# A change to a kernel

A Trainium2 kernel in raw Bass. Each change is traced through the code before it is run; then its result is given, and at the end why.

## The inputs

From the reference program:

~~~python
kernel_name = 'mk_vit_tower_cls_d1_tok_img2048_r4_21a9fa'
~~~

The reference program's inputs, by name, type and shape:

~~~text
x: float32 [16, 256, 64, 2]
cls_tok: float32 [1, 1, 512]
L0_tok_log_dt: float32 [256]
L0_tok_B_ri: float32 [256, 64, 2]
L0_tok_inv_A_real: float32 [256, 64]
L0_tok_A_imag: float32 [256, 64]
L0_attn_W_in: float32 [512, 4640]
L0_attn_b_in: float32 [4640]
L0_attn_conv_w: float32 [2560, 4]
L0_attn_conv_b: float32 [2560]
L0_attn_A_log: float32 [32]
L0_attn_D_param: float32 [32]
L0_attn_dt_bias: float32 [32]
L0_attn_norm_w: float32 [2048]
L0_attn_W_out: float32 [2048, 512]
L0_attn_b_out: float32 [512]
L0_attn_mup_vector: float32 [4640]
L0_ffn_SU_ug: float32 [512]
L0_ffn_SU_dp: float32 [2048]
L0_ffn_Wscale_ug: float32 [4096]
L0_ffn_Wscale_dp: float32 [512]
L0_ffn_W_up: float32 [2048, 512]
L0_ffn_W_gate: float32 [2048, 512]
L0_ffn_W_down: float32 [512, 2048]
~~~

## The kernel

This version passes the check below. Parts that the changes do not touch are left out, as marked.

~~~python
from contextlib import ExitStack
import numpy as np
import concourse.bass as bass
from concourse import mybir
F32 = mybir.dt.float32
F16 = mybir.dt.float16
ALU = mybir.AluOpType
ACT = mybir.ActivationFunctionType
P = 128
NB = 16
NH = 256
NS = 64
D = 512
L = NH + 1
KT = D // P
HEADS = 32
HD = 64
GROUPS = 8
GH = HEADS // GROUPS
LC = 2 * L - P
SD = 32
DS = HEADS * HD
ZT = DS // P
CT = (DS + 2 * GROUPS * SD) // P
PT = ZT + CT
PROJ = 2 * DS + 2 * GROUPS * SD + HEADS
# ... lines 27 to 29 left out
UNITS = NB * GROUPS
# ... lines 31 to 35 left out
PIECE = KT * UCOLS
# ... lines 37 to 39 left out
class Link:
    def __init__(self, eng, sem):
        self.eng, self.sem, self.n = eng, sem, 0
    def __call__(self, ins):
        ins.then_inc(self.sem, 1)
# ... lines 45 to 53 left out
def peeled(eng, first, stop, body):
    body(first)
    with eng.Fori(first + 1, stop) as i:
        body(i)
def s4_phase(nc, t, scratch):
    with ExitStack() as ctx:
        def sb(name, shape, dt=F32):
            return ctx.enter_context(nc.sbuf_tensor(name, shape, dt))
        def sem(name):
            return ctx.enter_context(nc.semaphore(name))
# ... lines 64 to 109 left out
        def _(sp):
            sp.dma_start(cls[:, :], t["cls"]).then_inc(cls_in, 16)
            for dst, src in ((inv, t["inv_A_real"]), (aim, t["A_imag"]), (bre, t["B_re"]), (bim, t["B_im"])):
                for h in range(2):
                    sp.dma_start(dst[NS * h:NS * h + NS, :], src).then_inc(loaded, 16)
# ... lines 115 to 151 left out
        def _(dve):
            link = Link(dve, chain)
            TT, TS, STT = nc.vector.tensor_tensor, nc.vector.tensor_scalar, nc.vector.scalar_tensor_tensor
# ... lines 155 to 206 left out
            def form(i):
# ... lines 208 to 221 left out
                def sums(s, step):
                    n = 2 * i + s
                    src = bay
                    if step == 0 and not static(i):
                        dve.wait_ge(mm_done, n - 1)
                    dve.wait_ge(v_step, 3 * n + step + 1)
                    dve.wait_ge(pool_part, 2 * n + (2 if step == 1 else 1))
                    if step == 1:
                        TT(uu[:, s, :, :], src.rearrange("p (h n) -> p h n", h=HC), ut[:, s, :, :], ALU.add).then_inc(uv_ready, 1)
                        return
                    hh = slice(HH * (step // 2), HH * (step // 2) + HH)
                    TT(v[:, s, hh, :], src.rearrange("p (h l) -> p h l", h=HH), vt[:, s, hh, :], ALU.add).then_inc(uv_ready, 1)
                products(0, 0)
                sums(0, 0)
                products(0, 1)
                sums(0, 1)
                products(0, 2)
                sums(0, 2)
                products(1, 0)
                sums(1, 0)
                products(1, 1)
                sums(1, 1)
                products(1, 2)
                sums(1, 2)
# ... lines 246 to 288 left out
def prep_phase(nc, t, scratch, keep):
    with ExitStack() as ctx:
        def sb(name, shape, dt=F32):
            return ctx.enter_context(nc.sbuf_tensor(name, shape, dt))
        def sem(name):
            return ctx.enter_context(nc.semaphore(name))
        WC = P * PT // 4
        hb, xc, sq = sb("p_hb", [P, 4, KT, L]), sb("p_xc", [P, 2, KT, L]), sb("p_sq", [P, 2, KT, L])
        Q = 65
        sd, rs = sb("p_sd", [P, 2, Q]), sb("p_rs", [P, 2, Q])
# ... lines 299 to 305 left out
        nw = sb("p_nw", [P, ZT])
        eps = sb("p_eps", [P, 1])
# ... lines 308 to 367 left out
        def _(pe):
            ones = keep["ones_d"]
            def mean(i, g):
# ... lines 371 to 374 left out
                for k in range(KT):
                    last = nc.tensor.matmul(mean_ps[s][:, 0:L], ones[:, :], hb[:, g, k, :], start=k == 0, stop=k == KT - 1)
                last.then_inc(mean_done, 1)
            def var(n, s):
# ... lines 379 to 382 left out
                for k in range(KT):
                    for r in range(4):
                        last = nc.tensor.matmul(var_ps[s][32 * r:32 * r + 32, 0:Q], ones[:, 0:32],
# ... lines 386 to 432 left out
        def _(act):
            A = act.activation
            act.wait_ge(consts, 7)
            act.wait_ge(small_in, 64)
            A(wdt_hi[:, :, :], wdt[:, :, :], ACT.Identity, scale=W_SCALE).then_inc(setup_act, 1)
            act.wait_ge(setup, 1)
            A(vec[:, 2:3], vec[:, 2:3], ACT.Exp).then_inc(setup_act, 1)
            act.wait_ge(setup, 5)
            def square(n, s):
# ... lines 442 to 444 left out
                A(sq[:, s, :, :], xc[:, s, :, :], ACT.Square).then_inc(squared, 1)
            square(0, 0)
            def four(i):
                for g in range(4):
# ... lines 449 to 453 left out
                    A(sd[:, s, :], var_ps[s][:, 0:Q], ACT.Sqrt, bias=eps[:, 0:1]).then_inc(sd_done, 1)
                    if not (static(n) and n == 0):
                        act.wait_ge(lo_done, n)
                        act.dma_start(scratch["xn"][n - 1], xsp[:, 1 - s, :, :, :]).then_inc(x_out[1 - s], 16)
                    act.wait_ge(w_in[s], 16 * (2 * i + g // 2 + 1))
                    A(keep["w_hi"][:, i, g * WC:g * WC + WC], wst[:, s, :], ACT.Identity, scale=W_SCALE).then_inc(w_hi_done, 1)
                    act.wait_ge(o_in[s], 16 * (2 * i + g // 2 + 1))
                    A(keep["o_hi"][:, n, :], ost[:, s, :], ACT.Identity, scale=nws).then_inc(o_hi_done, 1)
# ... lines 462 to 466 left out
                    A(xsp[:, s, 0, :, :], xc[:, s, :, :], ACT.Identity).then_inc(hi_done, 1)
                    if not (g == 0 and static(i) and i == 0):
                        dt_evac(n - 1, (g - 1) % 2, (g - 1) % 4, i if g else i - 1)
            def dt_evac(n, s, g, i):
                act.wait_ge(dt_mm, n + 1)
                rows = slice(HEADS * g, HEADS * g + HEADS)
                A(dtr[rows, i, :], dt_ps[s][rows, 0:L], ACT.Identity, scale=vec[rows, 0:1],
                  bias=vec[rows, 1:2]).then_inc(dt_out, 1)
# ... lines 475 to 479 left out
            act.dma_start(scratch["xn"][NB - 1], xsp[:, 1, :, :, :]).then_inc(x_out[1], 16)
            dt_evac(NB - 1, 1, 3, 3)
            act.wait_ge(dt_out, NB)
            A(sq[:, 0, :, :], dtr[:, :, :], ACT.Abs).then_inc(soft_act, 1)
            act.wait_ge(soft_act, 1)
            A(sq[:, 1, :, :], sq[:, 0, :, :], ACT.Exp, scale=-1.0).then_inc(soft_act, 1)
            act.wait_ge(dt_ready, 2)
            A(keep["a"][:, :, 0:L], sq[:, 0, :, :], ACT.Exp).then_inc(soft_act, 1)
        @block.vector
        def _(dve):
            TT, TS, STT = nc.vector.tensor_tensor, nc.vector.tensor_scalar, nc.vector.scalar_tensor_tensor
# ... lines 491 to 507 left out
            def four(i):
                for g in range(4):
# ... lines 510 to 514 left out
                    nc.vector.reciprocal(rs[:, s, :], sd[:, s, :]).then_inc(rs_done, 1)
# ... lines 516 to 523 left out
                    cols = slice(g * WC, g * WC + WC)
                    STT(out=keep["w_lo"][:, i, cols], in0=wst[:, s, :], scalar=W_SCALE, in1=keep["w_hi"][:, i, cols],
# ... lines 526 to 560 left out
        def _(pool):
            nc.gpsimd.memset(keep["ones_d"][:, :], 1.0 / D).then_inc(consts, 1)
            nc.gpsimd.memset(eps[:, :], EPS).then_inc(consts, 1)
# ... lines 564 to 575 left out
class Mamba:
    BANKS = 3
    STEP = 48
    FIRST = (8, 14, 18, 22, 27, 31, 36, 38)
    LATER = (0, 6, 12, 17, 23, 28, 34, 37)
    OUT = {1: (0, (0,)), 2: (1, (0,)), 3: (0, (1,)), 4: (1, (1,)), 5: (2, (0, 1)), 6: (3, (0, 1))}
    @staticmethod
    def sums(b, g):
        return g % 2 == 1 and not (static(b) and b == 0 and g == 1)
    @staticmethod
    def settles(b, g):
        return g % 2 == 0 and not (static(b) and b == 0 and g < 4)
    @staticmethod
    def base(b, g):
        if static(b) and b == 0:
            return Mamba.FIRST[g]
        return 1 + Mamba.STEP * b + Mamba.LATER[g]
    @staticmethod
    def bank(b, g):
# ... lines 595 to 610 stand in the diff
    @staticmethod
    def z_units(g):
        return (1, 2) if g == 0 else (g + 2,) if g < 6 else ()
    @staticmethod
    def out(b, g):
        return 5 if g % 2 else 2 if g == 6 else 4
    @staticmethod
    def out_tile(b, g):
        return Mamba.OUT.get(g) if not (static(b) and b == 0) else None
    @staticmethod
    def added(b, j, half):
        return 6 * b + (j + 1 if j < 2 and half == 0 else j + 3)
    @staticmethod
    def splits(b, g):
        if g == GROUPS - 1:
            return 8 * b
        return 8 * (b - 1) + 2 + 2 * g if g < 3 and not (static(b) and b == 0) else None
    @staticmethod
    def pair(b, g):
        return 2 + 10 * b + g
def mamba_phase(nc, t, scratch, keep):
    with ExitStack() as ctx:
        def sb(name, shape, dt=F32):
            return ctx.enter_context(nc.sbuf_tensor(name, shape, dt))
        def sem(name):
            return ctx.enter_context(nc.semaphore("m_" + name))
        L1 = L - P
        PB = Mamba.BANKS
        xn = sb("m_xn", [P, 2, KT, L], F16)
        HT = KT // 2
        hb, h1 = sb("m_hb", [P, HT, L]), sb("m_h1", [P, HT, L])
        vb, vm = sb("m_vb", [P, PT]), sb("m_vm", [P, PT])
        cw, cb = sb("m_cw", [P, CT, 4]), sb("m_cb", [P, CT])
        sc3, bi3 = sb("m_sc3", [P, CT]), sb("m_bi3", [P, CT])
        dp, bo = sb("m_dp", [P, ZT]), sb("m_bo", [P, KT])
# ... lines 646 to 651 left out
        yg = sb("m_yg", [P, GROUPS, 2, L])
        sq = sb("m_sq", [P, 3, L])
        sd, rs = sb("m_sd", [P, L1]), sb("m_rs", [P, 2, L])
        yn_hi, yn_lo = sb("m_yn_hi", [P, ZT, L], F16), sb("m_yn_lo", [P, ZT, L], F16)
        tailp, tailw = sb("m_tailp", [P, 2, 4]), sb("m_tailw", [P, GROUPS, 2])
        tailx, tail_dt = sb("m_tailx", [P, 2]), sb("m_tail_dt", [P, HEADS])
        ones_g, ones = sb("m_ones_g", [P, 32]), sb("m_ones", [P, P])
        eps, silu_eps = sb("m_eps", [P, 1]), sb("m_silu_eps", [P, 1])
        rot_in, rot_mid = sb("m_rot_in", [P, 2, PIECE]), sb("m_rot_mid", [P, PIECE])
        ident = keep["ident"]
        pi = [ctx.enter_context(nc.psum_tensor(f"m_pi{i}", [P, 512], F32)) for i in range(PB)]
        ident_ps = ctx.enter_context(nc.psum_tensor("m_ident", [P, LC], F32))
        pt = ctx.enter_context(nc.psum_tensor("m_pt", [P, 2, 2 * P], F32))
        pg = ctx.enter_context(nc.psum_tensor("m_pg", [P, 512], F32))
        py = [ctx.enter_context(nc.psum_tensor(f"m_py{i}", [P, 512], F32)) for i in range(2)]
# ... lines 667 to 674 left out
        tile_full, tile_free = sem("tile_full"), sem("tile_free")
        transposed, cb_done, heads_done = sem("transposed"), sem("cb_done"), sem("heads_done")
# ... lines 677 to 680 left out
        tailp_done, tailw_done, tail_step = sem("tailp_done"), sem("tailw_done"), sem("tail_step")
# ... lines 682 to 692 left out
        def last_bank(end, j):
            return pi[(end + 1 + j) % PB] if j < 2 else py[j - 2]
        @block.sync
        def _(sp):
            sp.dma_start(xn[:, :, :, :], scratch["xn"][0]).then_inc(xn_in, 16)
            for dst, src in ((vb, "b_in"), (vm, "mup"), (cb, "conv_b"), (dp, "D"), (bo, "b_out")):
                sp.dma_start(dst[:, :], t[src]).then_inc(small_in, 16)
# ... lines 700 to 712 left out
            def store_h1(b, j, at=None):
                sp.wait_ge(h1_done, Mamba.added(b, j, 1) if at is None else at)
# ... lines 715 to 734 left out
            def broadcast_rs(b, k):
                count = 8 * b + (2 * k + 1)
                sp.wait_ge(normed, count)
                sp.wait_ge(rs_done, count)
                sp.dma_start(scratch["rs"], sd[0:P:32, :]).then_inc(rs_out, 16)
                sp.wait_ge(rs_out, 64 * b + 16 * (k + 1))
                rows = scratch["rs"].rearrange("(e h) n -> h e n", h=2)
                sp.dma_start(rs[:, :, 0:L1], rows[0].partition_broadcast(P)).then_inc(rs_in, 16)
                sp.dma_start(rs[:, :, L1:L], rows[1][:, 1:L1].partition_broadcast(P)).then_inc(rs_in, 16)
            def batch(b):
                for g in range(GROUPS):
                    u = 8 * b + g
                    if g == GROUPS - 1 and not last(b):
                        sp.wait_ge(tile_full, Mamba.base(b, g - 1) + 2)
                        sp.dma_start(xn[:, :, :, :], scratch["xn"][b + 1]).then_inc(xn_in, 16)
                    if not (last(b) and g >= GROUPS - 2):
                        sp.wait_ge(heads_done, u + 1)
                        if g < GROUPS - 2:
                            decays(u + 2, b, g + 2, g % 2)
                        else:
                            decays(u + 2, b + 1, g + 2 - GROUPS, g % 2)
                    if Mamba.sums(b, g):
                        broadcast_rs(b, Mamba.duo(0, g))
# ... lines 758 to 770 left out
                        store_piece(b, store_at[g])
                    for j in load_at.get(g, ()):
                        load_piece(b, j)
            batches(sp, batch)
            broadcast_rs(NB, -1)
            load_h(NB - 1, 0)
            load_h(NB - 1, 1)
            for j in range(KT):
                store_h1(NB - 1, j, 6 * (NB - 1) + j + 1)
                if j < 2:
                    load_h(NB - 1, j + 2, 0)
            store_piece(NB - 1, 2)
            for j in range(2):
                sp.wait_ge(h1_out[j], 16 * 2 * NB)
            for j in range(3):
# ... lines 786 to 812 stand in the diff
                if not (static(n) and n == 0):
                    pe.wait_ge(y_step, 2 * n)
                for q in range(2):
                    for hh in range(2):
                        h = 2 * q + hh
                        rows, cols = slice(HD * hh, HD * hh + HD), slice(HD * h, HD * h + HD)
# ... lines 819 to 825 stand in the diff
                    for h in range(2):
# ... lines 827 to 833 stand in the diff
                pe.wait_ge(tile_free, tile - PB + 1)
                cols = slice(j * P, j * P + P)
                split_mm(pi[q][:, 0:L], GROUPS * halves[0], GROUPS * halves[-1] + GROUPS, lambda k: keep["o_hi"][:, k, cols],
                         lambda k: keep["o_lo"][:, k, cols], lambda k: yn_hi[:, k, :], lambda k: yn_lo[:, k, :])
            pe.wait_ge(consts, 6)
            pe.wait_ge(xn_in, 16)
            project_bc(0, 0, 0)
            project_bc(0, 0, 1)
            project_x(4, 4 % PB, 0)
            project_z(6, 6 % PB, 0)
            def batch(b):
                for g in range(GROUPS):
                    u = 8 * b + g
                    tile, q = Mamba.base(b, g), Mamba.bank(b, g)
                    x, z, nt = Mamba.x(b, g), Mamba.z(b, g), Mamba.norm(b, g)
                    def transpose():
                        pe.wait_ge(activated, Mamba.pair(b, g) + 1)
                        if not (static(b) and b == 0 and g == 0):
                            pe.wait_ge(xt_done, u)
                        for m in range(2):
                            for j in range(2):
                                ins = nc.tensor.transpose(pt[:, m, j * P:j * P + P], xs[:, g % 4, j, m * P:m * P + P], ident[:, 0:P])
                        ins.then_inc(transposed, 1)
# ... lines 857 to 866 stand in the diff
                        nc.tensor.matmul(pg[:, 0:L], bs[of, g // 4, 0:P], cs[of, g // 4, :],
                                         start=True, stop=True, tile_position=(SD * (g % 4), 0))
                        nc.tensor.matmul(pg[:, L:L + L1], bs[of, g // 4, P:2 * P], cs[of, g // 4, P:L], start=True, stop=True,
                                         tile_position=(SD * (g % 4), 0)).then_inc(cb_done, 1)
                    if g == 0:
                        pe.wait_ge(activated, 10 * b + 2)
                        c_times_b()
                        transpose()
# ... lines 875 to 904 stand in the diff
                pe.wait_ge(lo_done, 8 * (NB - 1) + stop // 2)
                pe.wait_ge(hi_done, 8 * (NB - 1) + stop // 2)
                for j in range(KT):
                    cols = slice(j * P, j * P + P)
                    for k in range(first, stop):
                        for m, (w, x) in enumerate((("o_hi", yn_hi), ("o_hi", yn_lo), ("o_lo", yn_hi))):
                            ins = nc.tensor.matmul(last_bank(end, j)[:, 0:L], keep[w][:, k, cols], x[:, k, :],
                                                   start=k == 0 and m == 0, stop=k == ZT - 1 and m == 2)
                    if stop == ZT:
                        ins.then_inc(tile_full, 1)
        @block.scalar
        def _(act):
            A = act.activation
            def pair(tile, q, p, c, g_slot):
                for j in range(2):
                    act.wait_ge(tile_full, tile + j + 1)
                    ps = pi[(q + j) % PB][:, 0:L]
                    A(xb[:, g_slot, j, 3:L + 3], ps, ACT.Identity, scale=vm[:, ZT + c + j:ZT + c + j + 1],
                      bias=vb[:, ZT + c + j:ZT + c + j + 1])
                    A(acc[:, g_slot, j, :], ps, ACT.Identity, scale=sc3[:, c + j:c + j + 1],
                      bias=bi3[:, c + j:c + j + 1]).then_inc(tile_free, 1)
            def project_pair(tile, q, p, c, slot):
                if not (static(p) and p < 2):
                    act.wait_ge(activated, p - 1)
                pair(tile, q, p, c, slot)
            def silu_x(p, slot, b, g):
                act.wait_ge(convolved, 6 * p + 6)
                u = 8 * b + g
                if not (static(b) and b == 0 and g < 4):
                    act.wait_ge(gated, u - 3)
                A(xs[:, g % 4, :, :], acc[:, slot, :, :], ACT.Silu).then_inc(activated, 1)
            def silu_c(b):
                act.wait_ge(convolved, 6 * (10 * b) + 6)
                if not (static(b) and b == 0):
                    act.wait_ge(cb_done, 8 * b)
                A(cs[:, :, :], acc[:, 0, :, :], ACT.Silu).then_inc(activated, 1)
            def silu_b(b):
                act.wait_ge(convolved, 6 * (10 * b) + 12)
# ... lines 943 to 949 stand in the diff
                for j in range(2):
# ... lines 951 to 966 stand in the diff
            def square(n, s, norm_tile):
                act.wait_ge(gated, n + 1)
                if norm_tile is not None:
                    act.wait_ge(tile_full, norm_tile + 1)
                if s % 2:
                    act.wait_ge(sq_summed, n)
                A(sq[:, s % 2:s % 2 + 2, :], yg[:, s, :, :], ACT.Square).then_inc(squared, 1)
            def high(n, g):
                act.wait_ge(normed, n + 2)
                A(yn_hi[:, 2 * g:2 * g + 2, :], yg[:, g, :, :], ACT.Identity).then_inc(hi_done, 1)
            def second_half(tile, q, b, j):
                act.wait_ge(h1_done, Mamba.added(b, j, 0))
                act.wait_ge(tile_full, tile + 1)
                A(hb[:, j % 2, :], pi[q % PB][:, 0:L], ACT.Identity,
                  scale=1.0 / (X_SCALE * O_SCALE)).then_inc(tile_free, 1)
            def residual(tile, q, b, j, bank=None):
                if not (static(b) and b == 0 and j < 2):
                    act.wait_ge(h1_out[j % 2], 16 * (2 * b + j // 2))
                act.wait_ge(tile_full, tile + 1)
                A(h1[:, j % 2, :], (bank or pi[q % PB])[:, 0:L], ACT.Identity, scale=1.0 / (X_SCALE * O_SCALE),
                  bias=bo[:, j:j + 1]).then_inc(tile_free, 1)
            act.wait_ge(consts, 6)
            A(ident_ps[:, 0:L1], ident[:, :], ACT.Identity).then_inc(ident_there, 1)
            A(ident_ps[:, L:LC], ident[:, :], ACT.Identity).then_inc(ident_there, 1)
            act.wait_ge(setup, 5)
            pair_bc(0, 0, 0, 0)
            pair_bc(0, 0, 0, 1)
            silu_c(0)
            silu_b(0)
            pair_x(4, 4 % PB, 0, 0)
            silu_x(2, 0, 0, 0)
            gates(6, 6 % PB, 0, 0)
            def batch(b):
                for g in range(GROUPS):
                    u = 8 * b + g
                    tile, q = Mamba.base(b, g), Mamba.bank(b, g)
                    x, z, nt = Mamba.x(b, g), Mamba.z(b, g), Mamba.norm(b, g)
# ... lines 1004 to 1024 stand in the diff
                        if not first:
                            square(u - 1, (g - 1) % 8, pair_norm)
                        if out_tile is not None:
                            (residual if out_tile[1][0] == 0 else second_half)(
                                tile + Mamba.out(b, g), q + Mamba.out(b, g), b - 1, out_tile[0])
                    if split is not None:
# ... lines 1031 to 1041 stand in the diff
                residual(end + 1 + j, end + 1 + j, NB - 1, j, last_bank(end, j))
        @block.vector
        def _(dve):
            TT, TS, STT = nc.vector.tensor_tensor, nc.vector.tensor_scalar, nc.vector.scalar_tensor_tensor
            nc.vector.memset(ident_ps[:, L1:L], 0.0).then_inc(consts, 1)
            nc.vector.memset(xb[:, :, :, 0:3], 0.0).then_inc(consts, 1)
            nc.vector.memset(ones[:, :], 1.0).then_inc(consts, 1)
            nc.vector.memset(ones_g[:, :], float(GROUPS) / DS / X_SCALE ** 2).then_inc(consts, 1)
            nc.vector.memset(eps[:, :], EPS / X_SCALE ** 2).then_inc(consts, 1)
            nc.vector.memset(tailp[:, :, :], 0.0).then_inc(consts, 1)
            dve.wait_ge(small_in, 16 * 6)
            TT(vb[:, :], vb[:, :], vm[:, :], ALU.mult).then_inc(setup, 1)
            dve.wait_ge(setup, 1)
            TS(vm[:, :], vm[:, :], 1.0 / (X_SCALE * W_SCALE), None, ALU.mult).then_inc(setup, 1)
            dve.wait_ge(setup, 2)
            TT(sc3[:, :], vm[:, ZT:], cw[:, :, 3], ALU.mult).then_inc(setup, 1)
            TT(bi3[:, :], vb[:, ZT:], cw[:, :, 3], ALU.mult).then_inc(setup, 1)
            dve.wait_ge(setup, 4)
            TT(bi3[:, :], bi3[:, :], cb[:, :], ALU.add).then_inc(setup, 1)
            def convolve(p, slot, c, tile):
                dve.wait_ge(tile_free, tile + 2)
                for k in (2, 1, 0):
                    for j in range(2):
                        if k < 2:
                            dve.wait_ge(convolved, 6 * p + 2 * (1 - k) + j + 1)
                        STT(out=acc[:, slot, j, :], in0=xb[:, slot, j, k:k + L], scalar=cw[:, c + j, k:k + 1],
                            in1=acc[:, slot, j, :], op0=ALU.mult, op1=ALU.add).then_inc(convolved, 1)
            def tokens(n, s, b, g):
                dve.wait_ge(transposed, n + 1)
                if not (static(n) and n < 2):
                    dve.wait_ge(heads_done, n - 1)
# ... lines 1073 to 1075 left out
            def scan(n, s, count, first, stop):
                dve.wait_ge(dec_in[s], count)
                if not (static(n) and n < 2):
                    dve.wait_ge(heads_done, n - 1)
                for h in range(first, stop):
                    nc.vector.tensor_tensor_scan(dec[:, s, h, :], dec[:, s, h, :], ident_ps[:, :], 0.0,
                                                 ALU.mult, ALU.add).then_inc(scanned, 1)
            def weigh(n, s):
                dve.wait_ge(cb_done, n + 1)
                dve.wait_ge(scanned, 4 * n + 4)
                TT(dec[:, s, :, :], dec[:, s, :, :], bcast(pg[:, 0:LC], 1, GH), ALU.mult).then_inc(weighted, 1)
            def tail_products(b):
                dve.wait_ge(activated, 10 * b + 2)
                if not (static(b) and b == 0):
                    dve.wait_ge(cb_done, 8 * b)
                for r in range(4):
# ... lines 1092 to 1097 stand in the diff
                for hh in range(2):
                    rows = slice(HD * hh, HD * hh + HD)
                    dt = tail_dt[rows, :].rearrange("p (g q e) -> p g q e", q=2, e=2)[:, :, :, hh]
                    TT(tailw[rows, :, :], dt, bcast(pg[rows, 400:408], 2, 2), ALU.mult).then_inc(tailw_done, 1)
            def output(n, s, g):
                dve.wait_ge(heads_done, n + 1)
                if not (static(n) and n < 8):
                    dve.wait_ge(lo_done, n - 7)
                    dve.wait_ge(hi_done, n - 7)
                for j in range(2):
                    c = 2 * g + j
                    STT(out=yg[:, s, j, :], in0=xs[:, g % 4, j, :], scalar=dp[:, c:c + 1], in1=py[j][:, 0:L],
                        op0=ALU.mult, op1=ALU.add).then_inc(y_step, 1)
            def invert(w, tile):
                dve.wait_ge(tile_free, tile + 1)
                nc.vector.reciprocal(sd[:, :], sd[:, :]).then_inc(rs_done, 2)
            dve.wait_ge(consts, 6)
            convolve(0, 0, ZT + 2, 0)
            convolve(1, 1, ZT, 2)
            convolve(2, 0, 0, 4)
            tail_products(0)
            dve.wait_ge(ident_there, 2)
            scan(0, 0, 16, 0, GH)
            def batch(b):
                for g in range(GROUPS):
                    u = 8 * b + g
                    tokens(u, g % 2, b, g)
                    weigh(u, g % 2)
                    tile, nt = Mamba.base(b, g), Mamba.norm(b, g)
                    follows, count = not (last(b) and g == GROUPS - 1), 16 * (4 * b + (g + 1) // 2 + 1)
                    if follows:
                        scan(u + 1, (g + 1) % 2, count, 0, 2)
                    if g < GROUPS - 1:
# ... lines 1131 to 1138 stand in the diff
                        invert(Mamba.duo(b, g), tile + nt)
                    if g == 0:
                        tail_weights(b)
                    output(u, g % 8, g % 8)
# ... lines 1143 to 1149 stand in the diff
            def gate(n, s, g, b1):
                pool.wait_ge(tailw_done, 2 * b1)
                pool.wait_ge(y_step, 2 * n + 2)
                if not (static(n) and n == 0):
                    pool.wait_ge(tail_step, 2 * n)
                TT(tailx[:, :], xs[:, g % 4, :, L - 1], tailw[:, g, :], ALU.mult).then_inc(tail_step, 1)
                pool.wait_ge(tail_step, 2 * n + 1)
                TT(yg[:, s, :, L - 1], yg[:, s, :, L - 1], tailx[:, :], ALU.add).then_inc(tail_step, 1)
                pool.wait_ge(tail_step, 2 * n + 2)
                TT(yg[:, s, :, :], yg[:, s, :, :], zs[:, g % 4, :, :], ALU.mult).then_inc(gated, 1)
            nc.gpsimd.memset(rs[:, :, :], 0.0).then_inc(normed, 1)
            def normalise(n, s, w):
                pool.wait_ge(rs_in, 32 * w + 32)
                pool.wait_ge(squared, n + 1)
                TT(yg[:, s, :, :], yg[:, s, :, :], bcast(rs[:, s % 2, :], 1, 2), ALU.mult).then_inc(normed, 1)
            def sum_squares(n, e):
# ... lines 1166 to 1171 left out
            def add_residual(b, j, tile, half=1):
                pool.wait_ge(tile_free, tile + 1)
# ... lines 1174 to 1178 left out
            def sum_tiles(b, j, tiles, before):
# ... lines 1180 to 1183 left out
                for level in range(tiles.bit_length() - 1):
                    src, dst = (x.rearrange("p (a two b) -> p a two b", two=2, b=(1 << level) * PIECE // tiles)
                                for x in (bufs[level % 2], bufs[1 - level % 2]))
                    TT(dst[:, :, 0, :], src[:, :, 0, :], src[:, :, 1, :], ALU.add).then_inc(piece_step, 1)
                    TT(dst[:, :, 1, :], src[:, :, 0, :], src[:, :, 1, :], ALU.subtract).then_inc(piece_step, 1)
                    before += 2
                    pool.wait_ge(piece_step, 16 * b + before)
            def batch(b):
                for g in range(GROUPS):
                    u = 8 * b + g
                    if not (static(b) and b == 0 and g == 0):
                        gate(u - 1, (g - 1) % 8, (g - 1) % 8, b if g == 0 else b + 1)
                    if not (static(b) and b == 0 and g == 0):
                        sum_squares(u - 1, (g - 1) % 2)
                    if Mamba.settles(b, g):
                        w = Mamba.duo(b, g - 1)
                        normalise(u - 4, (g - 4) % 8, w)
                        normalise(u - 3, (g - 3) % 8, w)
                    split = Mamba.splits(b, g)
                    if split is not None:
                        for e in range(2):
                            low(split + e, (2 + 2 * g) % 8 + e if g < 3 else e)
                    if g in (3, 5, 7) and not (last(b) and g == 7):
                        sum_tiles(b, g // 2 - 1, (IT, KT, KT)[g // 2 - 1], (0, 8, 12)[g // 2 - 1])
                    out_tile = Mamba.out_tile(b, g)
# ... lines 1209 to 1215 stand in the diff
                if g == 6:
                    sum_tiles(NB - 1, 2, KT, 12)
                if g in (4, 6):
                    for e in range(2):
                        normalise(UNITS - 8 + g + e, g + e, (UNITS - 8 + g) // 2)
                low(UNITS - 8 + g, g)
            for j in range(KT):
                add_residual(NB - 1, j, end + 1 + j, 0)
def ffn_phase(nc, t, scratch, keep, ffn, out):
    with ExitStack() as ctx:
        def sb(name, shape, dt=F32):
            return ctx.enter_context(nc.sbuf_tensor(name, shape, dt))
        def sem(name):
            return ctx.enter_context(nc.semaphore("f_" + name))
        h1 = sb("f_h1", [P, 2, KT, L])
        xc, sq = sb("f_xc", [P, KT, L]), sb("f_sq", [P, KT, L])
        sd, rs = sb("f_sd", [P, L]), sb("f_rs", [P, L])
# ... lines 1233 to 1238 left out
        eps = sb("f_eps", [P, 1])
# ... lines 1240 to 1247 left out
        pd = [ctx.enter_context(nc.psum_tensor(f"f_pd{i}", [P, 512], F32)) for i in range(2)]
# ... lines 1249 to 1269 left out
        x_hi, x_lo = sem("x_hi"), sem("x_lo")
# ... lines 1271 to 1286 left out
        def _(sp):
            sp.dma_start(had[:, :], t["hadamard"]).then_inc(had_in, 16)
            for n, (kind, c) in enumerate(turns):
# ... lines 1290 to 1293 left out
                if n == 0:
                    for dst, src in ((su, "SU_ug"), (sd_in, "SU_dp"), (ws_ug, "Wscale_ug"), (ws_dp, "Wscale_dp")):
                        sp.dma_start(dst[:, :], t[src]).then_inc(small_in, 16)
# ... lines 1297 to 1308 left out
        def _(pe):
            ones = keep["ones_d"]
            def mean(n):
# ... lines 1312 to 1314 left out
                nc.tensor.matmul(pm[:, 0:L], ones[:, :], total[:, 0, :], start=True, stop=True).then_inc(mean_done, 1)
            def var(n):
# ... lines 1317 to 1319 left out
                nc.tensor.matmul(pv[:, 0:L], ones[:, :], total[:, 1, :], start=True, stop=True).then_inc(var_done, 1)
            def split_mm(dst, k_tiles, w_hi, w_lo, x_hi, x_lo, done):
                for k in range(k_tiles):
                    for m, (w, x) in enumerate(((w_hi, x_hi), (w_hi, x_lo), (w_lo, x_hi))):
                        ins = nc.tensor.matmul(dst, w(k), x(k), start=k == 0 and m == 0,
                                               stop=k == k_tiles - 1 and m == 2)
                ins.then_inc(done, 1)
            def wide(dst, col, done):
                cols = slice(col, col + P)
                split_mm(dst[:, 0:L], KT, lambda k: ffn["ug_hi"][:, k, cols], lambda k: ffn["ug_lo"][:, k, cols],
# ... lines 1330 to 1345 left out
            def batch(b, s):
                pe.wait_ge(x_lo, b + 1)
                pe.wait_ge(x_hi, b + 1)
# ... lines 1349 to 1360 left out
                for j in range(KT):
                    if not (static(b) and b == 0 and j < 2):
                        pe.wait_ge(summed, 4 * b + j - 1)
                    cols = slice(j * P, j * P + P)
# ... lines 1365 to 1367 left out
                    for k in range(IT):
# ... lines 1369 to 1371 left out
                        for m, (w, x) in enumerate((("d_hi", m_hi), ("d_hi", m_lo), ("d_lo", m_hi))):
                            ins = nc.tensor.matmul(pd[j % 2][:, 0:L], ffn[w][:, k, cols], x[:, k, :],
                                                   start=k == 0 and m == 0, stop=k == IT - 1 and m == 2)
                    ins.then_inc(down_mm, 1)
            pairs(pe, batch)
        @block.scalar
        def _(act):
            A = act.activation
            def square(n):
# ... lines 1381 to 1383 left out
                A(sq[:, :, :], xc[:, :, :], ACT.Square).then_inc(squared, 1)
            def deviation(n):
                act.wait_ge(var_done, n + 1)
                if not (static(n) and n == 0):
                    act.wait_ge(rs_done, n)
                A(sd[:, :], pv[:, 0:L], ACT.Sqrt, bias=eps[:, 0:1]).then_inc(sd_done, 1)
            def high(n, mm):
                act.wait_ge(normed, n + 1)
                if mm is not None:
                    act.wait_ge(up_mm, mm)
                A(x2[:, 0, :, :], xc[:, :, :], ACT.Identity).then_inc(x_hi, 1)
            act.wait_ge(consts, 1)
            act.wait_ge(scales, 4)
            for n in range(len(turns)):
                for q in range(4):
                    act.wait_ge(rotated, 4 * n + q + 1)
                    for hi, src, scale in target(n, q, "hi"):
                        ins = A(hi, src, ACT.Identity, scale=scale)
                    ins.then_inc(w_hi_done, 1)
                if n == SQUARE_AT:
                    square(0)
                if n == ROOT_AT:
                    deviation(0)
                if n == HIGH_AT:
                    high(0, None)
            def mid_high(n, j):
                act.wait_ge(product, n + 1)
                A(m_hi[:, j, :], mid[:, j % 2, :], ACT.Identity).then_inc(mid_hi, 1)
            def batch(b, s):
                for j in range(IT):
# ... lines 1414 to 1417 left out
                    A(sg[:, j % 2, :], pgt[j % 2][:, 0:L], ACT.Silu, scale=ws_ug[:, IT + j:IT + j + 1]).then_inc(gate_act, 1)
# ... lines 1419 to 1424 left out
                    if more(b) and j == AT_VAR + 1:
                        deviation(b + 1)
# ... lines 1427 to 1431 left out
        def _(dve):
            TT, STT = nc.vector.tensor_tensor, nc.vector.scalar_tensor_tensor
            nc.vector.memset(eps[:, :], EPS).then_inc(consts, 1)
            def center(n, s):
                dve.wait_ge(mean_done, n + 1)
                if not (static(n) and n == 0):
                    dve.wait_ge(x_lo, n)
                    dve.wait_ge(x_hi, n)
                TT(xc[:, :, :], h1[:, s, :, :], bcast(pm[:, 0:L], 1, KT), ALU.subtract).then_inc(centered, 1)
            def normalise(n):
# ... lines 1442 to 1444 left out
                nc.vector.reciprocal(rs[:, :], sd[:, :]).then_inc(rs_done, 1)
# ... lines 1446 to 1457 left out
            for n in range(len(turns)):
                for q in range(4):
                    dve.wait_ge(w_hi_done, 4 * n + q + 1)
                    for (lo, src, scale), (hi, _, _) in zip(target(n, q, "lo"), target(n, q, "hi")):
                        ins = STT(out=lo, in0=src, scalar=scale, in1=hi, op0=ALU.mult, op1=ALU.subtract)
                    ins.then_inc(w_lo_done, 1)
# ... lines 1464 to 1494 left out
        def _(pool):
# ... lines 1496 to 1513 left out
            def low(n):
                pool.wait_ge(x_hi, n + 1)
                TT(x2[:, 1, :, :], xc[:, :, :], x2[:, 0, :, :], ALU.subtract).then_inc(x_lo, 1)
# ... lines 1517 to 1525 left out
def build(nc, t, out):
    def scr(name, shape, dt=F32):
        return nc.dram_tensor(f"scratch_{name}", shape, dt, kind="Internal").ap()
    scratch = {"h": scr("h", (NB, P, KT, L)), "xn": scr("xn", (NB, P, 2, KT, L), F16),
# ... lines 1530 to 1533 left out
    with ExitStack() as ctx:
        def sb(name, shape, dt=F32):
            return ctx.enter_context(nc.sbuf_tensor(name, shape, dt))
        keep = {"ident": sb("ident", [P, L - P]), "ones_d": sb("ones_d", [P, P])}
        with ExitStack() as inner:
            def sbi(name, shape, dt=F32):
                return inner.enter_context(nc.sbuf_tensor(name, shape, dt))
            keep |= {"dt_tok": sbi("dt_tok", [P, 2, NB, HEADS]),
                     "w_hi": sbi("w_hi", [P, KT, P * PT], F16), "w_lo": sbi("w_lo", [P, KT, P * PT], F16),
                     "o_hi": sbi("o_hi", [P, ZT, D], F16), "o_lo": sbi("o_lo", [P, ZT, D], F16)}
# ... lines 1544 to 1547 left out
        with ExitStack() as inner:
            def sbi(name, shape, dt=F32):
                return inner.enter_context(nc.sbuf_tensor(name, shape, dt))
# ... lines 1551 to 1554 left out
def _hadamard(n):
    h = np.ones((1, 1), np.float32)
# ... lines 1557 to 1561 left out
def _pieces(w, cols):
    w = w.reshape(-1, P, w.shape[1] // cols, cols).transpose(2, 1, 0, 3)
# ... lines 1564 to 1607 left out
~~~

## The check

Each version is built for the chip and then run in the instruction-level simulator with its race detector on. The run must end, and the outputs must be finite and agree with the reference within bounds. A version can fail by a data race, a semaphore race, a deadlock, NaN or inf, wrong values, a read of memory that it has not written, or a refusal by the build. The simulator fills memory that was never written with NaN and refuses most reads of bytes that still belong to an earlier tile. The race detector takes semaphore waits and drains, with what follows from them, as order. Queue order serves between TensorE's matmuls and transposes, except in the row-tile case below; on another engine it does not order a compute instruction's write after an earlier compute instruction's read, whatever the distance. It also counts as data races, when nothing orders them, two engines on one PSUM bank and 32-partition quadrant, reads included; two matmuls from different row tiles of one tiling mode into one bank and quadrant; and two Pool instructions in which different Q7 cores both read or both write the same 16 partitions, the cores being counted from each operand's start partition. A wait on an engine's compute instruction covers its earlier compute instructions. Most reads of SBUF or PSUM bytes last written under another tensor's name are refused, padding included.

## Change 1, to the kernel above

~~~diff
--- before.py
+++ after.py
@@ -595,16 +595,13 @@
         return Mamba.base(0 if static(b) and b == 0 else 1, g) % Mamba.BANKS
     @staticmethod
     def x(b, g):
-        return 7 if g == GROUPS - 1 else 0
+        return 5 if g == GROUPS - 1 else 0
     @staticmethod
     def z(b, g):
-        return 9 if g == GROUPS - 1 else 3 if Mamba.sums(b, g) else 2
+        return 7 if g == GROUPS - 1 else 3 if Mamba.sums(b, g) else 2
     @staticmethod
     def norm(b, g):
         return 0 if g == GROUPS - 1 else 2
-    @staticmethod
-    def tiles(g):
-        return 3 if g == GROUPS - 1 else 1
     @staticmethod
     def duo(b, g):
         return 4 * b + (g - 3) // 2
@@ -786,27 +783,27 @@
                 sp.wait_ge(piece_out[j], 16 * NB)
         @block.tensor
         def _(pe):
-            def split_mm(dst, first, stop, w_hi, w_lo, x_hi, x_lo):
+            def split_mm(dst, first, stop, w_hi, w_lo, x_hi, x_lo, count=1):
                 for k in range(first, stop):
                     for m, (w, x) in enumerate(((w_hi, x_hi), (w_hi, x_lo), (w_lo, x_hi))):
                         ins = nc.tensor.matmul(dst, w(k), x(k), start=k == first and m == 0,
                                                stop=k == stop - 1 and m == 2)
-                ins.then_inc(tile_full, 1)
-            def project(tile, q, cols):
+                ins.then_inc(tile_full, count)
+            def project(tile, q, cols, count=1):
                 if not static(tile) or tile >= PB:
                     pe.wait_ge(tile_free, tile - PB + 1)
                 cols = slice(cols * P, cols * P + P)
                 split_mm(pi[q][:, 0:L], 0, KT, lambda k: keep["w_hi"][:, k, cols], lambda k: keep["w_lo"][:, k, cols],
-                         lambda k: xn[:, 0, k, :], lambda k: xn[:, 1, k, :])
+                         lambda k: xn[:, 0, k, :], lambda k: xn[:, 1, k, :], count)
             def project_bc(tile, q, j):
                 for e in range(2):
                     project(tile + 2 * j + e, (q + 2 * j + e) % PB, 2 * ZT + 2 * (1 - j) + e)
             def project_x(tile, q, g):
                 for j in range(2):
                     project(tile + j, (q + j) % PB, ZT + 2 * g + j)
-            def project_z(tile, q, g):
+            def project_z(tile, q, g, count=1):
                 for j in range(2):
-                    project(tile + j, (q + j) % PB, 2 * g + j)
+                    project(tile + j, (q + j) % PB, 2 * g + j, count if j else 1)
             def heads(n, s):
                 pe.wait_ge(weighted, n + 1)
                 pe.wait_ge(xt_done, n + 1)
@@ -819,7 +816,7 @@
                         nc.tensor.matmul(py[q][rows, 0:L], xt[:, s, 0, cols], dec[:, s, h, 0:L], start=True, stop=False)
                         ins = nc.tensor.matmul(py[q][rows, P:L], xt[:, s, 1, cols], dec[:, s, h, L:LC], start=False, stop=True)
                 ins.then_inc(heads_done, 1)
-            def norm(tile, q, w, count):
+            def norm(tile, q, w):
                 pe.wait_ge(sq_summed, 2 * w + 2)
                 pe.wait_ge(tile_free, tile - PB + 1)
                 for e in range(2):
@@ -827,7 +824,7 @@
                         rows = slice(32 * (2 * e + h), 32 * (2 * e + h) + 32)
                         ins = nc.tensor.matmul(pi[q][rows, 0:L1], ones_g[:, :], sq[:, e, P * h:P * h + L1],
                                                start=True, stop=True)
-                ins.then_inc(tile_full, count)
+                ins.then_inc(tile_full, 1)
             def out_project(tile, q, b, j, halves):
                 pe.wait_ge(lo_done, 8 * b + 4 + 4 * halves[-1])
                 pe.wait_ge(hi_done, 8 * b + 4 + 4 * halves[-1])
@@ -857,10 +854,6 @@
                     def c_times_b():
                         if not (static(b) and b == 0 and g == 0):
                             pe.wait_ge(weighted, u)
-                        if g == 0:
-                            pe.wait_ge(tailp_done, 4 * b + 4)
-                            nc.tensor.matmul(pg[:, 400:408], ones[:, :], tailp[:, :, :].rearrange("p t r -> p (t r)"),
-                                             start=True, stop=True)
                         if g == 1:
                             pe.wait_ge(tailw_done, 2 * b + 2)
                         of = slice(SD * (g % 4), SD * (g % 4) + SD)
@@ -875,30 +868,36 @@
                     else:
                         transpose()
                         c_times_b()
+                    def tail_sums():
+                        if g == 0:
+                            pe.wait_ge(tailp_done, 4 * b + 4)
+                            nc.tensor.matmul(pg[:, 400:408], ones[:, :], tailp[:, :, :].rearrange("p t r -> p (t r)"),
+                                             start=True, stop=True)
                     def sums():
                         if Mamba.sums(b, g):
-                            norm(tile + nt, (q + nt) % PB, Mamba.duo(b, g), Mamba.tiles(g))
+                            norm(tile + nt, (q + nt) % PB, Mamba.duo(b, g))
                     if g == GROUPS - 1:
                         sums()
                         if not last(b):
                             pe.wait_ge(xn_in, 16 * (b + 2))
-                            project_bc(tile + 3, q + 3, 0)
+                            project_bc(tile + 1, q + 1, 0)
                         heads(u, g % 2)
                         if not last(b):
-                            project_bc(tile + 3, q + 3, 1)
+                            project_bc(tile + 1, q + 1, 1)
                             project_x(tile + x, q + x, 0)
-                            project_z(tile + z, q + z, 0)
+                            project_z(tile + z, q + z, 0, 3)
                     else:
                         project_x(tile + x, q + x, g + 1)
                         sums()
+                        tail_sums()
                         heads(u, g % 2)
                         for e, of in enumerate(Mamba.z_units(g)):
                             project_z(tile + z + 2 * e, q + z + 2 * e, of)
                         if Mamba.out_tile(b, g) is not None:
                             out_project(tile + Mamba.out(b, g), (q + Mamba.out(b, g)) % PB, b - 1, *Mamba.out_tile(b, g))
             batches(pe, batch)
-            end = Mamba.base(NB - 1, 7) + 3
-            norm(end, end % PB, UNITS // 2 - 1, 1)
+            end = Mamba.base(NB - 1, 7) + 1
+            norm(end, end % PB, UNITS // 2 - 1)
             pe.wait_ge(tile_free, end + 3 - PB)
             pe.wait_ge(y_step, 2 * UNITS)
             for first, stop in ((0, 8), (8, 12), (12, 16)):
@@ -943,7 +942,7 @@
                 if not (static(b) and b == 0):
                     act.wait_ge(cb_done, 8 * b)
                 A(bs[:, :, :], acc[:, 1, :, :], ACT.Silu).then_inc(activated, 1)
-            def gates(tile, q, b, g):
+            def gates(tile, q, b, g, count=1):
                 u = 8 * b + g
                 if not (static(b) and b == 0 and g < 4):
                     act.wait_ge(gated, u - 3)
@@ -951,16 +950,16 @@
                     act.wait_ge(tile_full, tile + j + 1)
                     c = 2 * g + j
                     A(zs[:, g % 4, j, :], pi[(q + j) % PB][:, 0:L], ACT.Silu, scale=vm[:, c:c + 1],
-                      bias=vb[:, c:c + 1]).then_inc(tile_free, 1)
+                      bias=vb[:, c:c + 1]).then_inc(tile_free, count if j else 1)
             def pair_x(tile, q, b, g):
                 project_pair(tile, q, Mamba.pair(b, g), 2 * g, g % 2)
             def pair_bc(tile, q, b, j):
                 project_pair(tile + 2 * j, q + 2 * j, 10 * b + j, ZT + 2 * (1 - j), j)
-            def deviation(tile, q, w, count):
-                act.wait_ge(tile_full, tile + count)
+            def deviation(tile, q, w):
+                act.wait_ge(tile_full, tile + 1)
                 if not (static(w) and w == 0):
                     act.wait_ge(rs_out, 16 * w)
-                A(sd[:, :], pi[q % PB][:, 0:L1], ACT.Sqrt, bias=eps[:, 0:1]).then_inc(tile_free, count)
+                A(sd[:, :], pi[q % PB][:, 0:L1], ACT.Sqrt, bias=eps[:, 0:1]).then_inc(tile_free, 1)
                 if not (static(w) and w == 0):
                     act.wait_ge(table_back, w)
                 A(silu_eps[:, :], eps[:, :], ACT.Silu).then_inc(table_back, 1)
@@ -1004,21 +1003,21 @@
                     first, out_tile, split = static(b) and b == 0 and g == 0, Mamba.out_tile(b, g), Mamba.splits(b, g)
                     pair_norm = tile + nt if Mamba.sums(b, g) else None
                     if g == GROUPS - 1:
-                        deviation(tile + nt, q + nt, Mamba.duo(b, g), Mamba.tiles(g))
+                        deviation(tile + nt, q + nt, Mamba.duo(b, g))
                         if not last(b):
-                            pair_bc(tile + 3, q + 3, b + 1, 0)
+                            pair_bc(tile + 1, q + 1, b + 1, 0)
                         square(u - 1, (g - 1) % 8, pair_norm)
                         if not last(b):
-                            pair_bc(tile + 3, q + 3, b + 1, 1)
+                            pair_bc(tile + 1, q + 1, b + 1, 1)
                             silu_c(b + 1)
                             pair_x(tile + x, q + x, b + 1, 0)
                             silu_b(b + 1)
                             silu_x(Mamba.pair(b + 1, 0), 0, b + 1, 0)
-                            gates(tile + z, q + z, b + 1, 0)
+                            gates(tile + z, q + z, b + 1, 0, 3)
                     else:
                         pair_x(tile + x, q + x, b, g + 1)
                         if Mamba.sums(b, g):
-                            deviation(tile + nt, q + nt, Mamba.duo(b, g), Mamba.tiles(g))
+                            deviation(tile + nt, q + nt, Mamba.duo(b, g))
                         silu_x(Mamba.pair(b, g + 1), (g + 1) % 2, b, g + 1)
                         for e, of in enumerate(Mamba.z_units(g)):
                             gates(tile + z + 2 * e, q + z + 2 * e, b, of)
@@ -1031,11 +1030,11 @@
                         for e in range(2):
                             high(split + e, (2 + 2 * g) % 8 + e if g < 3 else e)
             batches(act, batch)
-            end = Mamba.base(NB - 1, 7) + 3
+            end = Mamba.base(NB - 1, 7) + 1
             square(UNITS - 1, 7, None)
             for g in range(2, 4):
                 high(UNITS - 8 + g, g)
-            deviation(end, end, UNITS // 2 - 1, 1)
+            deviation(end, end, UNITS // 2 - 1)
             for g in range(4, 8):
                 high(UNITS - 8 + g, g)
             for j in range(KT):
@@ -1092,6 +1091,7 @@
                     of = slice(SD * r, SD * r + SD)
                     TT(tailp[of, :, r], bs[of, :, L - 1], cs[of, :, L - 1], ALU.mult).then_inc(tailp_done, 1)
             def tail_weights(b):
+                dve.wait_ge(heads_done, 8 * b + 1)
                 dve.wait_ge(tail_in, 16 * b + 16)
                 if not (static(b) and b == 0):
                     dve.wait_ge(gated, 8 * b)
@@ -1131,8 +1131,8 @@
                         convolve(Mamba.pair(b, g + 1), (g + 1) % 2, 2 * (g + 1), tile)
                     elif not last(b):
                         p = 10 * b + 10
-                        convolve(p, 0, ZT + 2, tile + 3)
-                        convolve(p + 1, 1, ZT, tile + 5)
+                        convolve(p, 0, ZT + 2, tile + 1)
+                        convolve(p + 1, 1, ZT, tile + 3)
                         convolve(p + 2, 0, 0, tile + Mamba.x(b, g))
                         tail_products(b + 1)
                     if Mamba.sums(b, g):
@@ -1143,7 +1143,7 @@
                     if follows:
                         scan(u + 1, (g + 1) % 2, count, 2, GH)
             batches(dve, batch)
-            invert(UNITS // 2 - 1, Mamba.base(NB - 1, 7) + 3)
+            invert(UNITS // 2 - 1, Mamba.base(NB - 1, 7) + 1)
         @block.gpsimd
         def _(pool):
             TT = nc.gpsimd.tensor_tensor
@@ -1209,7 +1209,7 @@
                     if out_tile is not None:
                         add_residual(b - 1, out_tile[0], Mamba.base(b, g) + Mamba.out(b, g), out_tile[1][0])
             batches(pool, batch)
-            end = Mamba.base(NB - 1, 7) + 3
+            end = Mamba.base(NB - 1, 7) + 1
             gate(UNITS - 1, 7, 7, NB)
             sum_squares(UNITS - 1, 1)
             for g in range(2, 8):
~~~

### Trace

1. Hunks in order.
 - `x`, `z`: offsets 7→5 and 9→7 at g=7; `tiles` removed. These set tile numbers and `pi` banks.
 - `split_mm`, `project`, `project_z`: gain `count`, the increment of `tile_full`.
 - `norm`: always increments `tile_full` by 1.
 - `c_times_b`: loses the tail matmul into `pg[:, 400:408]` and its `tailp_done` wait.
 - New `tail_sums` holds both, called after `project_x` and `sums()` and before `heads`. At g=7, bc goes at +1 and z carries count 3. `end` becomes base+1.
 - `gates`, `deviation`: `tile_free` counts move from deviation to the last gate.
 - ACT batch and ACT tail: matching offsets and `end`.
 - `tail_weights`: new `heads_done` wait.
 - DVE `convolve` and final `invert`: offsets.
 - Pool: `end`.

2. Tile numbers at b=0, g=7: base is `FIRST[7]` = 38. Norm takes 38, bc 39..42, x 43 and 44, z 45 and 46. `tile_full` then reads 39 after norm, 43 after bc, 45 after x, 46 after the first z, and 49 after the second (+3). `base(1, 0)` = 1+48+0 = 49, so numbering closes. A middle batch, b=1: base(1,7) = 86, norm 86, bc 87..90, x 91 and 92, z 93 and 94 with +3 giving 97 = base(2,0).

3. Can a skipped number release a bank early? The project wait is `tile_free >= tile - PB + 1` with PB = 3. Tile 39 goes to bank 0 and waits for 37, meaning tile 36 of bank 0 is free. Tile 41 is bank 2 and waits for 39, the deviation of tile 38. Tile 46 is bank 1 and waits for 44, so tile 43 is free. Tile 49 is bank 1 and waits for 47. After the first gate `tile_free` is 46, so only the second gate, which adds 3, meets it. That gate is the reader of bank 1. Tile 50 (bank 2) waits for 48 and tile 51 (bank 0) for 49; both follow the second gate. Closed.

4. ACT and DVE counts. `gates(tile + z, ..., 3)` waits 46 and 47; the jump 46→49 meets 47 only after the second z tile. `convolve(p, 0, ZT + 2, tile + 1)` waits `tile_free` 38+1+2 = 41, reached when bc 39 and 40 are evacuated. The next waits are 43 and 45, which match bc 41, 42 and x 43, 44. `invert(..., tile + nt)` waits 39, the deviation alone. `square` waits `tile_full` 39, which is exactly the norm that reads `sq`. These close. Only ACT increments `tile_free`, and only PE increments `tile_full`, in the printed lines.

5. Last batch: base(15,7) = 1+720+37 = 758, `end` = 759. Norm 758 lies in bank 2, norm 759 in bank 0. `pe.wait_ge(tile_free, end + 3 - PB)` waits 759, the deviation of 758. `last_bank` gives pi[760%3] = pi[1], pi[761%3] = pi[2], then py. Neither is bank 0, still read by the last deviation. `residual(end + 1 + j)` waits `tile_full` 761+j, and norm 759 brought it to 760. `add_residual` waits `tile_free` 761+j, after deviation made 760. `invert` waits 760. Closed.

6. Does the new DVE wait create a cycle? `dve.wait_ge(heads_done, 8 * b + 1)` stands in `tail_weights(b)` at g=0, after `tokens` and `weigh`, before `output(u, ...)`, which itself starts with `dve.wait_ge(heads_done, n + 1)`, n = 8b. PE's `heads` needs `weighted`, `xt_done` and `y_step` of the previous unit, all issued earlier on DVE. No cycle arises. The wait also orders the read of `pg[rows, 400:408]` after the moved matmul, since `heads` follows `tail_sums` on PE and matmuls complete in order.

7. Does the moved matmul meet another access to `pg`? `pg` is `[P, 512]` F32, 2 KiB per partition: one bank. The matmul writes columns 400:408 on all 128 partitions. The DVE line `TT(dec..., bcast(pg[:, 0:LC], 1, GH), ALU.mult).then_inc(weighted, 1)` reads columns 0:386 of the same bank on all partitions. It starts after `cb_done >= n + 1` and `scanned >= 4n + 4`. In the old order the tail matmul preceded the `cb_done` increment, so the wait covered it. Now it comes after that increment.

8. Does any wait between `cb_done` and `tail_sums` imply `weighted` for unit 8b? At b=0, g=0 the PE sequence is: `activated >= 2`, `c_times_b` (cb_done becomes 1), `transpose` with `activated >= pair(0,0) + 1` = 3, `project_x(8, ...)` with `tile_free` 6 and 7, no `sums` (g even), then `tailp_done >= 4`. `activated` 3 comes from `silu_x(2, ...)`. `tile_free` 6 and 7 come from `pair_x(4)` and the first of `gates(6)`, neither of which needs `weigh(0)`. `tailp_done` 4 comes from `tail_products(0)`, which DVE issues before `scan(0, ...)` and `weigh(0)`. So none of these waits lies after the read.

9. The opposite direction: does `weigh(0)` wait for the tail matmul? It waits on `cb_done` 1, which precedes it, and on `scanned`. The preceding `tokens` waits `transposed` 1, also before it. `tail_sums` increments nothing; the next PE increment after it that DVE sees is `heads_done`, and `heads` itself needs `weighted`. So the tail matmul and the `weigh` read are unordered both ways.

10. A middle batch, b=1: `tail_products(1)` runs in g=7 of batch 0, so `tailp_done >= 8` is again met before `weigh(8)`. `project_x(49)` waits `tile_free` 47 and 48, from the gates of the batch-0 tail. `c_times_b` waits `weighted` 8, which covers unit 7 only. The pair stays unordered in every batch.

11. Do disjoint columns (400:408 against 0:386) excuse it? The Trainium skill's PSUM page states that a different address in the same bank and quadrant still collides between two engines, with no stall by the hardware. The check counts it as a race too. The suspicion is a finding.

12. Legality: `ones[:, :]`, `tailp` and `pg` keep their shapes, and `ones` and `tailp` their writers. No space changes.

13. The tile renumbering holds on every printed count. The forecast is a data race at batch 0, g=0: the TensorE write of `pg[:, 400:408]` against VectorE's `weigh` read of the same bank and quadrants, with no semaphore between them. The structural order is missing on every schedule, so a detector that goes by waits should report it before any value is compared.

Verdict before the run: it fails with a data race (chance of passing: 4 in 100).

### Result

The version failed with a data race.

~~~text
PsumBankConflict: PSUM bank conflict (core 0): DVE READ(m_pg) and the earlier PE WRITE(m_pg) both use PSUM bank 5, partitions 0-31, and nothing orders them: the earlier instruction is PE instruction #967 and engine DVE is only synchronized with PE instructions through #942.
Prior Instruction I-2812 :  PE Matmult wait:S[m_tailp_done]>=4 out=[dt.float32@m_pg_set+400:[[512, 128], [1, 8]]] in=[dt.float32@m_tailp_set:[[8, 128], [1, 8]], dt.float32@m_ones_set:[[128, 128], [1, 128]]] start_tensor_calc=True stop_tensor_calc=True tile_size=(128, 128) tile_position=(0, 0) 
Current Instruction I-7480 : DVE TensorTensor wait:S[m_scanned]>=4 out=[dt.float32@m_dec_set:[[3088, 128], [1, 1544]]] in=[dt.float32@m_dec_set:[[3088, 128], [1, 1544]], dt.float32@m_pg_set:[[512, 128], [0, 4], [1, 386]]] op=AluOpType.mult  update:S[m_weighted]++1
~~~

## Trying a fix

Steps 7 to 9 already found this fault. PE instruction #967, wait `m_tailp_done` >= 4, is the moved write of `m_pg_set+400`; the DVE TensorTensor waiting `m_scanned` >= 4 is `weigh`, ordered only through PE #942. The write needs `weighted` of unit `u`, which `heads` awaits next anyway.

~~~diff
--- before.py
+++ after.py
@@ -871,4 +871,5 @@
                     def tail_sums():
                         if g == 0:
+                            pe.wait_ge(weighted, u + 1)
                             pe.wait_ge(tailp_done, 4 * b + 4)
                             nc.tensor.matmul(pg[:, 400:408], ones[:, :], tailp[:, :, :].rearrange("p t r -> p (t r)"),
~~~

With `weighted` at `u + 1`, the `weigh` read of `pg` is over before the tail matmul writes. `tail_weights` reads after `heads_done`, and the next `c_times_b` waits for `tailw_done`, so the other side holds. No cycle should arise, since `weigh` needs only `cb_done`, `scanned` and earlier work, and `heads` waits for the same count. The remaining risk is a fault in the renumbered tiles or in left-out lines that the first race hid. Chance of passing: 91 in 100.

The patched version passed the check.

The pass confirms that the wait for `weighted` at `u + 1` orders the tail matmul after the `weigh` read, with no deadlock and no further fault in the check; the patched version was not run on a chip. The patch cures the fault and keeps the whole change. It gives up the overlap of that matmul with `weigh`, and running it ahead of `weigh`; the fault was that nothing ordered the two. `heads`, after its own `weighted` wait, is by the printed code another place for the matmul.

## Why change 1 failed

The deciding rule is on the Trainium skill's PSUM page and in the check: two engines on one bank and quadrant collide even at disjoint columns. Before the change the tail matmul stood inside `c_times_b`, ahead of the `cb_done` increment, and that increment covered it. A chip is exposed as well: on overlap that page reports `PSUM_COLLISION` and wrong read data. Whether the two overlap in time there is not run.

The trace in hindsight. The forecast was right, by the real cause. Steps 7 to 9 decided it, and step 11 supplied the bank rule. One statement is false. Step 10 says the wait for `weighted` 8 "covers unit 7 only", but eight increments cover units 0 to 7; unit 8 stays uncovered, so the finding stands. The tile numbers recount correctly: 38 to 49 in batch 0, 86 to 97 in batch 1, 758 and 759 at the end. The patched version keeps that renumbering and the new `heads_done` wait, and its pass settles both for the check. Step 6 places the `xt_done` increment on the DVE, but no printed line shows it, so that part rests on left-out lines; steps 7 to 9, which decided the forecast, rest on printed lines except for those left out of `tokens` and of the sync engine's block, and the message confirms that nothing orders the pair.

To carry over. When a matmul moves past the instruction whose increment released another engine's reader of the same PSUM bank and quadrant, find another wait, already there or added, that orders it against that reader, even where the columns are disjoint.
